# A change to a kernel

A Trainium2 kernel in Tile for eight cores. Each change is traced through the code before it is run; then its result is given, and at the end why.

## The inputs

From the reference program:

~~~python
kernel_name = 'mk_recurrent_d1_jaxref_r4_ee35cf'
_drawn_inputs = setup_float32
def setup_float32(seed: int=0):
    np.random.seed(seed)
    _w = jnp.asarray
    def _L0_attn_setup():
        import jax, jax.numpy as jnp
        import numpy as np
        N_HEADS = 16
        ROPE_BASE = 10000.0
        def _rope(x):
            B, L, H, Dh = x.shape
            half = Dh // 2
            inv_freq = 1.0 / ROPE_BASE ** (jnp.arange(0, half, dtype=jnp.float32) / half)
            ang = jnp.arange(L, dtype=jnp.float32)[:, None] * inv_freq[None, :]
            cos = jnp.concatenate([jnp.cos(ang), jnp.cos(ang)], axis=-1).astype(x.dtype)
            sin = jnp.concatenate([jnp.sin(ang), jnp.sin(ang)], axis=-1).astype(x.dtype)
            cos = cos[None, :, None, :]
            sin = sin[None, :, None, :]
            x1, x2 = (x[..., :half], x[..., half:])
            rot = jnp.concatenate([-x2, x1], axis=-1)
            return x * cos + rot * sin
        key = jax.random.key(0)
        k1, k2, k3 = jax.random.split(key, 3)
        B, L, D = (2, 512, 256)
        x = jax.random.normal(k1, (B, L, D), dtype=jnp.float32)
        w_qkv = jax.random.normal(k2, (3 * D, D), dtype=jnp.float32) * D ** (-0.5)
        w_out = jax.random.normal(k3, (D, D), dtype=jnp.float32) * D ** (-0.5)
        return {'x': x, 'w_qkv': w_qkv, 'w_out': w_out}
    _L0_attn_in = _L0_attn_setup()
    def _L0_ffn_setup():
        import jax, jax.numpy as jnp
        import numpy as np
        B, S, H, E, D = (4, 1024, 256, 8, 64)
        key = jax.random.key(0)
        k0, k1, k2, k3, k4 = jax.random.split(key, 5)
        scale_h = 1.0 / np.sqrt(H)
        scale_d = 1.0 / np.sqrt(D)
        return {'x': jax.random.normal(k0, (B, S, H), dtype=jnp.float32), 'gate_w': jax.random.normal(k1, (E, H), dtype=jnp.float32) * scale_h, 'wg': jax.random.normal(k2, (E, H, D), dtype=jnp.float32) * scale_h, 'wu': jax.random.normal(k3, (E, H, D), dtype=jnp.float32) * scale_h, 'wd': jax.random.normal(k4, (E, D, H), dtype=jnp.float32) * scale_d}
    _L0_ffn_in = _L0_ffn_setup()
    _d = {'L0_attn_x': _L0_attn_in['x'], 'L0_attn_w_qkv': _L0_attn_in['w_qkv'], 'L0_attn_w_out': _L0_attn_in['w_out'], 'L0_ffn_gate_w': _L0_ffn_in['gate_w'], 'L0_ffn_wg': _L0_ffn_in['wg'], 'L0_ffn_wu': _L0_ffn_in['wu'], 'L0_ffn_wd': _L0_ffn_in['wd']}
    _x0 = _d['L0_attn_x']
    _d['L0_attn_x'] = jax.random.normal(jax.random.fold_in(jax.random.key(0), 1), (2, 2048, 256), dtype=_x0.dtype)
    del _x0
    return _d
def setup_float32(seed=0):
    import zlib
    import numpy as np
    out = dict(_drawn_inputs(seed))
    spreads = {}
    factors = {}
    for name, (base, spread) in spreads.items():
        noise = np.random.default_rng([zlib.crc32(name.encode()), seed]).standard_normal(out[name].shape)
        drawn = base * np.exp(spread * noise) if base else spread * noise
        out[name] = jnp.asarray(drawn.astype(out[name].dtype))
    for name, factor in factors.items():
        out[name] = (out[name] * factor).astype(out[name].dtype)
    return out
def setup_inputs():
    return {k: jnp.asarray(v).astype(jnp.bfloat16) for k, v in setup_float32(0).items()}
~~~

## The kernel

This version passes the check below.

~~~python
import numpy as np
import ml_dtypes
import concourse.bass as bass
import concourse.tile as tile
from concourse import mybir
F32 = mybir.dt.float32
BF16 = mybir.dt.bfloat16
ALU = mybir.AluOpType
AF = mybir.ActivationFunctionType
AX = mybir.AxisListType
B, L, D = 2, 2048, 256
H, DH = 16, 16
E, FD = 8, 64
EPS = 1e-5
NCH = 4
RING = 3
RSUM_MIN, RSUM_MAX = 1e-36, 1e25
RUNS = [(0, 0, 512), (1, 0, 512), (2, 0, 256), (3, 0, 256), (2, 256, 256), (3, 256, 128), (3, 384, 64), (3, 448, 64)]
def input_shard_spec():
    return {"L0_attn_x": ("core_a", None, None)}
def _tables():
    half = DH // 2
    inv = (1.0 / np.float32(10000.0) ** (np.arange(half, dtype=np.float32) / half)).astype(np.float32)
    ang = np.arange(L, dtype=np.float32)[:, None] * inv[None, :]
    cos, sin = np.cos(ang), np.sin(ang)
    pos = np.arange(L).reshape(NCH, 128, 4).transpose(0, 2, 1).reshape(-1)
    c8, s8 = cos[pos].T, sin[pos].T
    c16, s16 = np.concatenate([c8, c8]), np.concatenate([s8, s8])
    tk = np.tile(np.concatenate([c16, s16]), (4, 1)).reshape(128, NCH, 512)
    cq = 0.25 * np.tile(np.concatenate([c16, c16]), (4, 1)).reshape(128, NCH, 512)
    sq = 0.25 * np.tile(np.concatenate([s16, s16]), (4, 1)).reshape(128, NCH, 512)
    tk = np.concatenate([tk, tk[:, :3]], axis=1)
    bf = ml_dtypes.bfloat16
    return tk.astype(bf), np.stack([cq, sq], axis=2).astype(bf)
def _expanders():
    keep = np.zeros((16, 16), np.float32)
    rot = np.zeros((16, 16), np.float32)
    for d in range(16):
        keep[d, d] = 1
    for d in range(8):
        rot[d + 8, d] = -1
        rot[d, d + 8] = 1
    out = np.zeros((4, 128, 128), np.float32)
    out[3] = np.eye(128)
    for h in range(4):
        for half in (0, 64):
            r, c = slice(half + h * 16, half + h * 16 + 16), h * 32
            for m, (a, b) in enumerate(((keep, keep), (rot, rot), (keep, rot))):
                out[m, r, c : c + 16] = a
                out[m, r, c + 16 : c + 32] = b
    return np.ascontiguousarray(out.transpose(1, 0, 2)).astype(ml_dtypes.bfloat16)
def _den_rows():
    sel = np.zeros((128, 260), np.float32)
    sel[:, 0:128] = np.eye(128)
    for m in range(128):
        sel[32 * (m // 32) + 16, 128 + m] = 1
    for h in range(4):
        sel[32 * h + 16, 256 + h] = 1
    return sel
def kernel(tc, ins, outs):
    nc = tc.nc
    x = ins["L0_attn_x"]
    wqkv, wout = ins["L0_attn_w_qkv"], ins["L0_attn_w_out"]
    gate, wg, wu, wd = (ins["L0_ffn_" + n] for n in ("gate_w", "wg", "wu", "wd"))
    out = outs[0]
    tk_np, cs_np = _tables()
    tk_d = nc.inline_tensor(tk_np, name="rope_k")
    cs_d = nc.inline_tensor(cs_np, name="rope_q")
    ex_d = nc.inline_tensor(_expanders(), name="expanders")
    sd_d = nc.inline_tensor(_den_rows(), name="den_rows")
    io_d = nc.inline_tensor(np.tile(np.arange(E, dtype=np.float32), (128, 4, 1)), name="iota_e")
    from contextlib import ExitStack
    with ExitStack() as es:
        const = es.enter_context(tc.sbuf_pool(name="const", bufs=1))
        work = es.enter_context(tc.sbuf_pool(name="work", bufs=2))
        pp = es.enter_context(tc.sbuf_pool(name="pp", bufs=6))
        ps_s = es.enter_context(tc.psum_pool(name="ps_s", bufs=RING))
        ps_o = es.enter_context(tc.psum_pool(name="ps_o", bufs=1))
        ps_m = es.enter_context(tc.psum_pool(name="ps_m", bufs=7 - 2 * RING))
        def misc(shape, dtype=F32):
            return ps_m.tile(shape, dtype, tag="m", name="m")
        pid = nc.sync.partition_id()
        xr = [const.tile([128, 4, 256], BF16, name=f"x{c}") for c in range(NCH)]
        w_sb = const.tile([128, 6, 256], BF16, name="w_sb")
        ex_sb = const.tile([128, 4, 128], BF16, name="ex_sb")
        ident = ex_sb[:, 3]
        tk = const.tile([128, NCH, 512], BF16, name="tk")
        cs = const.tile([128, 2, 512], BF16, name="cs")
        def load_x(c, ts=slice(0, 4)):
            off = nc.sync.snap(((pid + c) & 3) * 512)
            nc.sync.dma_start(
                out=xr[c][:, ts, :], in_=x[0, bass.ds(off, 512), :].rearrange("(p t) d -> p t d", t=4)[:, ts, :]
            )
        nc.scalar.dma_start(out=w_sb[:], in_=wqkv[:, :].rearrange("(b p) d -> p b d", p=128))
        load_x(0, slice(0, 2))
        load_x(0, slice(2, 4))
        nc.sync.dma_start(out=ex_sb[:], in_=ex_d[:, :, :])
        load_x(1)
        r = nc.sync.snap(pid & 3)
        nc.sync.dma_start(out=cs[:], in_=cs_d[:, bass.ds(r, 1), :, :].rearrange("p o a n -> p (o a) n"))
        nc.sync.dma_start(out=tk[:], in_=tk_d[:, bass.ds(r, NCH), :])
        for c in range(2, NCH):
            load_x(c)
        wout_sb = const.tile([128, 2, 256], BF16, name="wout_sb")
        nc.sync.dma_start(out=wout_sb[:], in_=wout[:, :].rearrange("(b p) d -> p b d", p=128))
        gate_sb = const.tile([E, 256], BF16, name="gate_sb")
        nc.sync.dma_start(out=gate_sb[:], in_=gate[:, :])
        iota = const.tile([128, 4, E], F32, name="iota")
        nc.sync.dma_start(out=iota[:], in_=io_d[:, :, :])
        selden = const.tile([128, 260], F32, name="selden")
        nc.sync.dma_start(out=selden[:], in_=sd_d[:, :])
        wg_sb = const.tile([128, 2, E, FD], BF16, name="wg_sb")
        wu_sb = const.tile([128, 2, E, FD], BF16, name="wu_sb")
        for kk in range(2):
            for src, dst in ((wg, wg_sb), (wu, wu_sb)):
                nc.sync.dma_start(
                    out=dst[:, kk], in_=src[:, kk * 128 : (kk + 1) * 128, :].rearrange("e p d -> p e d")
                )
        wd_sb = const.tile([128, 4, 256], BF16, name="wd_sb")
        nc.sync.dma_start(
            out=wd_sb[:], in_=wd[:, :, :].rearrange("e d h -> (e d) h").rearrange("(b p) h -> p b h", p=128)
        )
        mhalf = const.tile([128, 4], F32, name="mhalf")
        ones = const.tile([128, 512], BF16, name="ones")
        wx = [const.tile([128, 3, 2, 128], BF16, name=f"wx{g}") for g in range(4)]
        wvT = const.tile([128, 2, 256], BF16, name="wvT")
        woT = const.tile([128, 2, 256], BF16, name="woT")
        gwT = const.tile([128, 2, E], BF16, name="gwT")
        def expand_mm(g, ps, ms=range(3)):
            rows = slice(64 * (g % 2), 64 * (g % 2) + 64)
            for i, m in enumerate(ms):
                for kk in range(2):
                    nc.tensor.matmul(
                        ps[:, i, kk, :],
                        w_sb[rows, g // 2 + (2 if m == 2 else 0), kk * 128 : (kk + 1) * 128],
                        ex_sb[rows, m, :],
                        start=True,
                        stop=True,
                    )
        def expand(g):
            ps = ps_s.tile([128, 2, 512], F32, name="s")
            pv = ps[:].rearrange("p a (m k n) -> p (a m) k n", m=2, k=2)
            expand_mm(g, pv)
            return lambda: act_copy(wx[g][:], pv[:, 0:3])
        def expand_part(g, ms):
            ps = misc([128, len(ms), 2, 128])
            expand_mm(g, ps, ms)
            dve_copy(wx[g][:, ms.start : ms.stop], ps[:])
        def flip_mm(src, extra=0):
            bank = misc([128, 512])
            warm(extra, bank[:])
            ps = bank[:, 0:256].bitcast(BF16).rearrange("p (k n) -> p k n", k=2)
            for kk in range(2):
                for b in range(2):
                    nc.tensor.transpose(
                        ps[:, kk, b * 128 : (b + 1) * 128], src[:, b, kk * 128 : (kk + 1) * 128], ident
                    )
            return ps
        act_copy = lambda o, i: nc.scalar.copy(out=o, in_=i)
        dve_copy = lambda o, i: nc.vector.tensor_copy(out=o, in_=i)
        xnT = [const.tile([128, 2, 512], BF16, name=f"xnT{c}") for c in range(NCH)]
        va_all = const.tile([128, 16, H, 32], BF16, name="va")
        va = [va_all[:, 4 * c : 4 * c + 4] for c in range(NCH)]
        kT_all = const.tile([128, 4, NCH * 512], BF16, name="kT")
        kT = [[kT_all[:, g, c * 512 : c * 512 + 512] for c in range(NCH)] for g in range(4)]
        qT_all = const.tile([128, 4 * 512], BF16, name="qT")
        qT = [qT_all[:, g * 512 : g * 512 + 512] for g in range(4)]
        nmean0 = const.tile([128, 4], F32, name="nmean0")
        sts, mvs, rstds, xns = {}, {}, {}, {}
        def stats(c, ts=range(4)):
            if c not in sts:
                sts[c] = work.tile([128, 4, 6], F32, name="st")
            for t in ts:
                nc.vector.bn_stats(out=sts[c][:, t, :], in_=xr[c][:, t, :])
        def moments(c):
            st = sts.pop(c)
            mv = work.tile([128, 4, 2], F32, name="mv")
            for t in range(4):
                nc.vector.bn_aggr(out=mv[:, t, :], in_=st[:, t, :])
            nmean = work.tile([128, 4], F32, name="nmean")
            nc.vector.tensor_scalar(nmean[:], mv[:, :, 0], -1.0, None, ALU.mult)
            ve = work.tile([128, 4], F32, name="ve")
            rstd = work.tile([128, 4], F32, name="rstd")
            nc.gpsimd.tensor_scalar(ve[:], mv[:, :, 1], 1.0, EPS, ALU.mult, ALU.add)
            nc.gpsimd.tensor_tensor(out=rstd[:], in0=ve[:], in1=mhalf[:], op=ALU.pow)
            nmr = work.tile([128, 4], F32, name="nmr")
            nc.gpsimd.tensor_tensor(out=nmr[:], in0=nmean[:], in1=rstd[:], op=ALU.mult)
            rstds[c] = rstd, nmr
        mv0 = const.tile([128, 4, 2], F32, name="mv0")
        epst = const.tile([128, 1], F32, name="epst")
        mv1 = const.tile([128, 4, 2], F32, name="mv1")
        def stats_moments(c, mv, ts):
            st = work.tile([128, 4, 6], F32, name="st")
            for i, t in enumerate(ts):
                nc.vector.bn_stats(out=st[:, t, :], in_=xr[c][:, t, :])
                if i:
                    nc.vector.bn_aggr(out=mv[:, t - 1, :], in_=st[:, t - 1, :])
            nc.vector.bn_aggr(out=mv[:, ts[-1], :], in_=st[:, ts[-1], :])
        def root(var):
            std = work.tile([128, 4], F32, name="std")
            n = var.shape[1]
            nc.scalar.activation(std[:, 0:n], var, AF.Sqrt, bias=epst[:])
            return std[:, 0:n]
        def one_over(std):
            rstd = work.tile([128, 4], F32, name="rstd")
            nc.vector.reciprocal(rstd[:, 0 : std.shape[1]], std)
            return rstd
        xns[0] = [const.tile([128, 256], BF16, name=f"xn0_{t}") for t in range(4)]
        xns[1] = [const.tile([128, 256], BF16, name=f"xn1_{t}") for t in range(4)]
        nmean1 = const.tile([128, 4], F32, name="nmean1")
        def centred(c, t, rstd, eng=None):
            (eng or nc.gpsimd).tensor_scalar(
                xns[c][t][:], xr[c][:, t, :], (nmean0, nmean1)[c][:, t : t + 1], rstd, ALU.add, ALU.mult
            )
        def normed(c, engines="PPPP"):
            rstd, nmr = rstds.pop(c)
            xns[c] = xn = [const.tile([128, 256], BF16, name=f"xn{c}_{t}") for t in range(4)]
            for t in range(4):
                if engines[t] == "A":
                    nc.scalar.activation(
                        xn[t][:], xr[c][:, t, :], AF.Identity, bias=nmr[:, t : t + 1], scale=rstd[:, t : t + 1]
                    )
                else:
                    (nc.vector if engines[t] == "D" else nc.gpsimd).tensor_scalar(
                        xn[t][:], xr[c][:, t, :], rstd[:, t : t + 1], nmr[:, t : t + 1], ALU.mult, ALU.add
                    )
        def turn_mm(ps, xn, ts):
            for t in ts:
                for kk in range(2):
                    nc.tensor.transpose(
                        ps[:, kk, t * 128 : (t + 1) * 128], xn[t][:, kk * 128 : (kk + 1) * 128], ident
                    )
        def turn(c):
            ps = misc([128, 2, 512], BF16)
            turn_mm(ps, xns.pop(c), range(4))
            dve_copy(xnT[c][:], ps[:])
        def turn_first(spare):
            xn = xns.pop(0)
            ps = [misc([128, 2, 512], BF16), spare[:, 0:512].bitcast(BF16).rearrange("p (k n) -> p k n", k=2)]
            for i in range(2):
                turn_mm(ps[i], xn, (2 * i, 2 * i + 1))
            for i in range(2):
                cols = slice(i * 256, i * 256 + 256)
                dve_copy(xnT[0][:, :, cols], ps[i][:, :, cols])
        def project(dst, g, m, c, cols=slice(0, 512)):
            for kk in range(2):
                nc.tensor.matmul(dst, wx[g][:, m, kk, :], xnT[c][:, kk, cols], start=kk == 0, stop=kk == 1)
        def keys(g, c):
            ps = misc([128, 512])
            project(ps[:], g, 2, c)
            nc.vector.tensor_tensor(out=kT[g][c], in0=ps[:], in1=tk[:, c, :], op=ALU.mult)
        qtmps = {}
        def query_half(g, i):
            if i == 0:
                qtmps[g] = work.tile([128, 2, 512], F32, name="qtmp")
            ps = misc([128, 512])
            project(ps[:], g, i, 0)
            nc.vector.tensor_tensor(out=qtmps[g][:, i], in0=ps[:], in1=cs[:, i, :], op=ALU.mult)
            if i == 1:
                tmp = qtmps.pop(g)
                nc.gpsimd.tensor_tensor(out=qT[g], in0=tmp[:, 0], in1=tmp[:, 1], op=ALU.add)
        def values_mm(ps, c, ts):
            for i, t in enumerate(ts):
                for kk in range(2):
                    nc.tensor.matmul(
                        ps[:, i, :],
                        xnT[c][:, kk, t * 128 : (t + 1) * 128],
                        wvT[:, kk, :],
                        start=kk == 0,
                        stop=kk == 1,
                    )
        def values_out(ps, c, t0, n):
            dve_copy(
                va[c][:, t0 : t0 + n, :, 0:16].rearrange("p t h d -> p (t h) d"),
                ps.rearrange("p t (h d) -> p (t h) d", d=16),
            )
        def values(c, t2):
            ps = misc([128, 2, 256])
            values_mm(ps, c, (2 * t2, 2 * t2 + 1))
            values_out(ps[:], c, 2 * t2, 2)
        xT = const.tile([128, 2, 512], BF16, name="xT")
        oneh = const.tile([128, 4, E], F32, name="oneh")
        gsil = const.tile([128, 4, 256], F32, name="gsil")
        def router0():
            bank = misc([128, 512])
            warm(1, bank[:])
            ps = bank[:, 0:E].bitcast(BF16).rearrange("p (k n) -> p k n", k=2)
            for kk in range(2):
                nc.tensor.transpose(ps[:, kk, :], gate_sb[:, kk * 128 : (kk + 1) * 128], ident[0:E, 0:E])
            dve_copy(gwT[:], ps)
        def router1():
            ps = misc([128, 2, 512], BF16)
            for t in range(4):
                for kk in range(2):
                    nc.tensor.transpose(
                        ps[:, kk, t * 128 : (t + 1) * 128], xr[0][:, t, kk * 128 : (kk + 1) * 128], ident
                    )
            dve_copy(xT[:], ps[:])
        def router2():
            ps = misc([128, 5, E])
            for kk in range(2):
                nc.tensor.matmul(ps[:, 4, :], ones[:, 0:128], gwT[:, kk, :], start=kk == 0, stop=kk == 1)
            for t in range(4):
                for kk in range(2):
                    nc.tensor.matmul(
                        ps[:, t, :],
                        xT[:, kk, t * 128 : (t + 1) * 128],
                        gwT[:, kk, :],
                        start=kk == 0,
                        stop=kk == 1,
                    )
            raw = work.tile([128, 5, E], F32, name="raw")
            dve_copy(raw[:], ps[:])
            lg = work.tile([128, 4, E], F32, name="lg")
            for t in range(4):
                nc.vector.scalar_tensor_tensor(
                    out=lg[:, t, :],
                    in0=raw[:, 4, :],
                    scalar=nmean0[:, t : t + 1],
                    in1=raw[:, t, :],
                    op0=ALU.mult,
                    op1=ALU.add,
                )
            mx = work.tile([128, 4], F32, name="mx")
            nc.vector.tensor_reduce(out=mx[:], in_=lg[:], axis=AX.X, op=ALU.max)
            eq = work.tile([128, 4, E], F32, name="eq")
            nc.vector.tensor_tensor(
                out=eq[:], in0=lg[:], in1=mx[:].unsqueeze(2).to_broadcast([128, 4, E]), op=ALU.is_equal
            )
            nc.vector.scalar_tensor_tensor(
                out=eq[:], in0=eq[:], scalar=-float(E), in1=iota[:], op0=ALU.mult, op1=ALU.add
            )
            nc.vector.tensor_reduce(out=mx[:], in_=eq[:], axis=AX.X, op=ALU.min)
            nc.vector.tensor_tensor(
                out=oneh[:], in0=eq[:], in1=mx[:].unsqueeze(2).to_broadcast([128, 4, E]), op=ALU.is_equal
            )
        rgs, its, itTs = {}, {}, {}
        def expert_in(t, w):
            ps = misc([128, E, FD])
            for kk in range(2):
                nc.tensor.matmul(ps[:], xnT[0][:, kk, t * 128 : (t + 1) * 128], w[:, kk], start=kk == 0, stop=kk == 1)
            return ps
        def expert0(t):
            pg = expert_in(t, wg_sb)
            rgs[t] = rg = work.tile([128, E, FD], BF16, name="rg")
            nc.vector.scalar_tensor_tensor(
                out=rg[:],
                in0=pg[:],
                scalar=0.0,
                in1=oneh[:, t, :].unsqueeze(2).to_broadcast([128, E, FD]),
                op0=ALU.max,
                op1=ALU.mult,
            )
        def expert1(t):
            pu = expert_in(t, wu_sb)
            rg = rgs.pop(t)
            ru = work.tile([128, E, FD], BF16, name="ru")
            nc.vector.tensor_tensor(out=ru[:], in0=rg[:], in1=pu[:], op=ALU.mult)
            its[t] = it = work.tile([128, E * FD], BF16, name="it")
            nc.gpsimd.tensor_tensor(
                out=it[:], in0=ru[:].rearrange("p e d -> p (e d)"), in1=rg[:].rearrange("p e d -> p (e d)"), op=ALU.mult
            )
        def expert2(t0):
            ps = misc([128, 2, 4, 128], BF16)
            for i in range(2):
                it = its.pop(t0 + i)
                for b in range(4):
                    nc.tensor.transpose(ps[:, i, b, :], it[:, b * 128 : (b + 1) * 128], ident)
            itTs[t0] = itT = work.tile([128, 2, 4, 128], BF16, name="itT")
            dve_copy(itT[:], ps[:])
        ymoe = const.tile([128, 4, 256], F32, name="ymoe")
        def expert3(t0):
            itT = itTs.pop(t0)
            py = misc([128, 2, 256])
            for i in range(2):
                for b in range(4):
                    nc.tensor.matmul(py[:, i, :], itT[:, i, b, :], wd_sb[:, b, :], start=b == 0, stop=b == 3)
            dve_copy(ymoe[:, t0 : t0 + 2, :], py[:])
        def silu():
            th = const.tile([128, 4, 256], F32, name="th")
            nc.scalar.activation(th[:], ymoe[:], AF.Tanh, scale=0.5)
            nc.vector.scalar_tensor_tensor(
                out=gsil[:], in0=th[:], scalar=1.0, in1=ymoe[:], op0=ALU.add, op1=ALU.mult
            )
        attT_all = const.tile([128, 2 * 512], BF16, name="attT")
        attT = [attT_all[:, m * 512 : m * 512 + 512] for m in range(2)]
        atts = const.tile([128, 2, 4, 2, 4, 16], BF16, name="atts")
        qab = const.tile([128, 2, 512], BF16, name="qab")
        def score_mm(s, g, q0, qw, banks, j, qs=None):
            qs = qs or [qT[g]]
            for n, q in enumerate(qs):
                for b, (kts, h) in enumerate(banks):
                    rows = slice(32 * h, 32 * h + 32)
                    c, t = divmod(kts[j], 4)
                    nc.tensor.matmul(
                        s[:, b, j * qw : (j + 1) * qw],
                        kT[g][c][rows, t * 128 : (t + 1) * 128],
                        q[rows, q0 : q0 + qw],
                        start=n == 0,
                        stop=n == len(qs) - 1,
                    )
        def exp_tile(s):
            p = pp.tile([128, 2, 512], BF16, name="p")
            nc.scalar.activation(p[:], s[:], AF.Exp)
            return p
        def mix_mm(o, p, g, q0, qw, banks, j):
            cols = slice(q0, q0 + qw) if g == 0 else slice(0, qw)
            for b, (kts, h) in enumerate(banks):
                c, t = divmod(kts[j], 4)
                nc.tensor.matmul(
                    o[32 * h : 32 * h + 32, cols],
                    va[c][:, t, 4 * g + h, :],
                    p[:, b, j * qw : (j + 1) * qw],
                    start=kts[j] == 0 and (g, q0) != (0, 256),
                    stop=kts[j] == 15,
                    tile_position=(0, 32 * h),
                )
        def mix_turned(o, p, g, qw, banks, j):
            for b, (kts, h) in enumerate(banks):
                c, t = divmod(kts[j], 4)
                p0 = 64 * (h // 2)
                nc.tensor.matmul(
                    o[p0 : p0 + 64, h % 2, :],
                    p[:, b, j * qw : (j + 1) * qw],
                    va[c][:, t, 4 * g + h, :],
                    start=(kts[j], h % 2) == (0, 0),
                    stop=(kts[j], h % 2) == (15, 1),
                    tile_position=(0, p0),
                )
        oTs = {}
        rsum = const.tile([128, 4, 4, 4], F32, name="rsum")
        safe = const.tile([128, 8], BF16, name="safe")
        def in_range_few(i, rd):
            rows, n = slice(0, rd.shape[0]), rd.shape[1]
            hi = work.tile([128, n], F32, name="hi")
            nc.vector.tensor_scalar(hi[rows], rd, RSUM_MAX, None, ALU.is_le)
            nc.vector.scalar_tensor_tensor(
                out=safe[rows, i : i + n], in0=rd, scalar=RSUM_MIN, in1=hi[rows], op0=ALU.is_ge, op1=ALU.mult
            )
        def in_range():
            hi = work.tile([128, 1], F32, name="hi")
            lo = work.tile([128, 1], F32, name="lo")
            rd = rsum[:].rearrange("p g t h -> p (g t h)")
            nc.vector.tensor_reduce(out=hi[:], in_=rd, axis=AX.X, op=ALU.max)
            nc.vector.tensor_reduce(out=lo[:], in_=rd, axis=AX.X, op=ALU.min)
            nc.vector.tensor_scalar(hi[:], hi[:], RSUM_MAX, None, ALU.is_le)
            nc.vector.scalar_tensor_tensor(
                out=safe[:, 0:1], in0=lo[:], scalar=RSUM_MIN, in1=hi[:], op0=ALU.is_ge, op1=ALU.mult
            )
        def close_copy(o, g, q0, qw):
            oTs[g, q0] = oT = work.tile([128, qw], F32, name="oT")
            dve_copy(oT[:], o)
        def close_div(g, q0, qw, extra=0):
            oT = oTs.pop((g, q0))
            nq, n = max(qw // 128, 1), min(qw, 128)
            rows = slice(0, n)
            bank = misc([128, 512])[:]
            warm(extra, bank)
            ps = bank[rows, 0 : nq * 128].rearrange("p (t h d) -> p t h d", t=nq, h=4)
            for t in range(nq):
                nc.tensor.transpose(
                    ps[:, t].rearrange("p h d -> p (h d)"), oT[:, t * 128 : t * 128 + n], selden[:, 0:128]
                )
            rd = rsum[rows, g, q0 // 128 : q0 // 128 + nq, :]
            nc.vector.reciprocal(rd, ps[:, :, :, 16])
            nc.vector.tensor_tensor(
                out=atts[rows, g // 2, q0 // 128 : q0 // 128 + nq, g % 2],
                in0=ps[:, :, :, 0:16],
                in1=rd.unsqueeze(3).to_broadcast([n, nq, 4, 16]),
                op=ALU.mult,
            )
            return rd
        def close_turn(m, q0, qw, extra=0):
            bank = misc([128, 512])[:]
            warm(extra, bank)
            ps = bank[:, 0:256].bitcast(BF16)
            n = min(qw, 128)
            for t in range(max(qw // 128, 1)):
                nc.tensor.transpose(
                    ps[:, t * 128 : t * 128 + n],
                    atts[0:n, m, q0 // 128 + t].rearrange("p g h d -> p (g h d)"),
                    ident[0:n, 0:n],
                )
            dve_copy(attT[m][:, q0 : q0 + qw], ps[:, 0:qw])
        def turn_half():
            bank = misc([128, 512])[:]
            warm(2, bank)
            ps = bank[0:64, 0:32].bitcast(BF16)
            rows = slice(64, 128)
            nc.tensor.transpose(
                ps, atts[rows, 1, 3, 0].rearrange("p h d -> p (h d)"), ident[rows, rows], tile_position=(64, 0)
            )
            dve_copy(attT[1][0:64, 448:512], ps)
        def close_last(o):
            rd = work.tile([128, 2], F32, name="rd2")
            nc.vector.reciprocal(rd[:], o[:, :, 16])
            at = work.tile([128, 2, 16], BF16, name="at")
            nc.vector.tensor_tensor(
                out=at[:], in0=o[:, :, 0:16], in1=rd[:].unsqueeze(2).to_broadcast([128, 2, 16]), op=ALU.mult
            )
            in_range_few(1, rd[:])
            ps = ps_s.tile([128, 2, 1024], BF16, tag="s", name="s")
            for p0 in (0, 64):
                rows, c0 = slice(p0, p0 + 64), 64 + p0 // 2
                nc.tensor.transpose(
                    ps[c0 : c0 + 32, 0, 0:64],
                    at[rows].rearrange("p h d -> p (h d)"),
                    ident[rows, rows],
                    tile_position=(p0, c0),
                )
            dve_copy(attT[1][64:128, 448:512], ps[64:128, 0, 0:64])
        fin = [const.tile([128, nt, 256], BF16, name=f"fin{i}") for i, nt in enumerate((2, 1, 1))]
        fin.append(const.tile([128, 1, 264], BF16, name="fin3"))
        pys = {}
        def out_mm(q0, n, ms=range(2)):
            t, p0 = divmod(q0, 128)
            for m in ms:
                nc.tensor.matmul(
                    pys[t][p0 : p0 + n],
                    attT[m][:, q0 : q0 + n],
                    woT[:, m, :],
                    start=m == 0,
                    stop=m == 1,
                    tile_position=(0, p0),
                )
        def out_sum(q0, n):
            t, rows = q0 // 128, slice(q0 % 128, q0 % 128 + n)
            i, k = {0: (0, 0), 128: (0, 1), 256: (1, 0), 384: (2, 0), 448: (3, 0)}[q0]
            sg = work.tile([128, 256], BF16, name="sg")
            nc.vector.tensor_tensor(out=sg[rows], in0=pys[t][rows], in1=gsil[rows, t, :], op=ALU.mult)
            nc.vector.tensor_tensor(out=fin[i][rows, k, 0:256], in0=sg[rows], in1=xr[0][rows, t, :], op=ALU.add)
        def finish(q0, n, extra=0):
            bank = misc([128, 512])
            warm(extra, bank[:])
            pys[q0 // 128] = bank[:, 0:256]
            out_mm(q0, n)
            out_sum(q0, n)
        every = [const.tile([128, 8, 256 * nt], BF16, name=f"every{i}") for i, nt in enumerate((2, 1, 1))]
        every.append(const.tile([128, 8, 264], BF16, name="every3"))
        def gather():
            parts = []
            for i, (q0, qw) in enumerate(((0, 256), (256, 128), (384, 64), (448, 64))):
                t0, nt = q0 // 128, max(1, qw // 128)
                rows = slice(q0 % 128, q0 % 128 + min(qw, 128))
                mine = fin[i][rows].rearrange("p t d -> p (t d)")
                parts.append((every[i][rows], mine, rows, slice(t0, t0 + nt)))
            with tc.collective(
                replica_groups=[list(range(8))], shared_outs=[dst for dst, _, _, _ in parts], sems=len(parts)
            ) as cc:
                for sem, (dst, mine, _, _) in zip(cc.sems, parts):
                    cc.remote_dma_broadcast_einops(dst, mine, remote_sem=sem, repeat="R p f -> S p R f")
                for sem, (dst, _, _, _) in zip(cc.sems, parts):
                    cc.wait_inc(sem, 16, acquire=[dst])
            for dst, _, rows, ts in parts:
                nt = ts.stop - ts.start
                nc.sync.dma_start(
                    out=out[:, :, :].rearrange("b (r p t) d -> p (b r) t d", r=4, t=4)[rows, :, ts, :],
                    in_=dst[:, :, 0 : nt * 256].rearrange("p r (t d) -> p r t d", d=256),
                )
        hmask = const.tile([128, 4], F32, name="hmask")
        at_all = const.tile([128, 2 * 4 * 128], BF16, name="at_all")
        def slow_head(qs, ks, vs):
            ss = [ps_s.tile([128, 2, 512], F32, name="s") for _ in range(2)]
            nmx = work.tile([128, 3], F32, name="nmx")
            for c in range(NCH):
                nc.tensor.matmul(
                    ss[c // 2][:, c % 2, :], qs[:], ks[:, c * 512 : c * 512 + 512], start=True, stop=True
                )
            for j in range(2):
                nc.vector.tensor_reduce(
                    out=nmx[:, j : j + 1], in_=ss[j][:].rearrange("p a n -> p (a n)"), axis=AX.X, op=ALU.max
                )
            nc.vector.tensor_tensor(out=nmx[:, 2:3], in0=nmx[:, 0:1], in1=nmx[:, 1:2], op=ALU.max)
            nc.vector.tensor_scalar(nmx[:, 2:3], nmx[:, 2:3], -1.0, None, ALU.mult)
            o = ps_o.tile([128, 32], F32, tag="o", name="o")
            for j in range(2):
                p = pp.tile([128, 2, 512], BF16, name="p")
                nc.scalar.activation(p[:], ss[j][:], AF.Exp, bias=nmx[:, 2:3])
                pt = misc([128, 8, 128], BF16)
                for k in range(8):
                    nc.tensor.transpose(pt[:, k, :], p[:, k // 4, (k % 4) * 128 : (k % 4) * 128 + 128], ident)
                pts = work.tile([128, 8, 128], BF16, name="pts")
                dve_copy(pts[:], pt[:])
                for k in range(8):
                    kt = 8 * j + k
                    nc.tensor.matmul(o[:], pts[:, k, :], vs[:, kt, :], start=kt == 0, stop=kt == 15)
            rd = work.tile([128, 1], F32, name="rd1")
            nc.vector.reciprocal(rd[:], o[:, 16:17])
            at = work.tile([128, 16], BF16, name="at1")
            nc.vector.tensor_scalar(at[:], o[:, 0:16], rd[:], None, ALU.mult)
            return at
        def slow_path():
            with tc.For_i(0, 64, 1) as i:
                qs = work.tile([128, 128], BF16, name="qs")
                ks = work.tile([128, NCH * 512], BF16, name="ks")
                vs = work.tile([128, 16, 32], BF16, name="vs")
                nc.gpsimd.tensor_tensor(
                    out=qs[:],
                    in0=qT_all[:, bass.ds((i & 60) * 32, 128)],
                    in1=hmask[:, bass.ds(i & 3, 1)].to_broadcast([128, 128]),
                    op=ALU.mult,
                )
                nc.gpsimd.tensor_copy(
                    out=ks[:], in_=kT_all[:].rearrange("p g n -> p (g n)")[:, bass.ds((i & 48) * 128, NCH * 512)]
                )
                nc.gpsimd.tensor_copy(
                    out=vs[:],
                    in_=va_all[:].rearrange("p t h d -> p t (h d)")[:, :, bass.ds((i & 48) * 8 + (i & 3) * 32, 32)],
                )
                at = slow_head(qs, ks, vs)
                nc.gpsimd.tensor_copy(
                    out=at_all[:, bass.ds((i & 32) * 16 + (i & 12) * 32 + (i & 16) * 4 + (i & 3) * 16, 16)], in_=at[:]
                )
            with tc.For_i(0, 8, 1) as i:
                at = work.tile([128, 128], BF16, name="at2")
                nc.gpsimd.tensor_copy(out=at[:], in_=at_all[:, bass.ds(i * 128, 128)])
                ps = misc([128, 128], BF16)
                nc.tensor.transpose(ps[:], at[:], ident)
                turned = work.tile([128, 128], BF16, name="turned")
                dve_copy(turned[:], ps[:])
                nc.gpsimd.tensor_copy(out=attT_all[:, bass.ds(i * 128, 128)], in_=turned[:])
            for q0, n in ((0, 128), (128, 128), (256, 128), (384, 64), (448, 64)):
                finish(q0, n)
            gather()
        def later(f, *args):
            return lambda: f(*args)
        def warm(n, ps=None):
            if ps is None:
                ps = misc([128, 512])[:]
            for _ in range(n):
                nc.tensor.matmul(ps, ones[:, 0:128], ones[:], start=True, stop=True)
        ET = mybir.EngineType
        es.enter_context(tc.manual_schedule(engines={ET.PE, ET.DVE, ET.Pool, ET.Activation}))
        nc.gpsimd.memset(ones[:], 1.0)
        nc.gpsimd.memset(epst[:], EPS)
        nc.gpsimd.memset(mhalf[:], -0.5)
        nc.gpsimd.memset(rsum[:, 3, 3, :], 1.0)
        nc.gpsimd.memset(safe[:], 1.0)
        for c in range(NCH):
            nc.gpsimd.memset(va[c][:, :, :, 16:32], 1.0)
        junk = const.tile([128, 2], F32, name="junk")
        nc.scalar.activation(junk[:, 0:1], epst[:], AF.Sqrt)
        warm(9)
        copies = [expand(0), expand(1)]
        wv_ps = flip_mm(w_sb[:, 4:6, :])
        stats_moments(0, mv0, range(4))
        std = root(mv0[:, :, 1])
        nc.gpsimd.tensor_scalar(nmean0[:], mv0[:, :, 0], -1.0, 0.0, ALU.mult, ALU.add)
        act_copy(wvT[:], wv_ps)
        spare = ps_s.tile([128, 1024], F32, tag="s", name="s")
        warm(3, spare[:, 0:512])
        for f in copies:
            f()
        stats_moments(1, mv1, range(1))
        rstd = one_over(std)
        for t in range(4):
            centred(0, t, rstd[:, t : t + 1], nc.vector if t < 3 else None)
        turn_first(spare)
        stats_moments(1, mv1, range(1, 2))
        std = root(mv1[:, 0:2, 1])
        nc.scalar.activation(junk[:, 1:2], epst[:], AF.Exp)
        nc.gpsimd.tensor_scalar(nmean1[:, 0:2], mv1[:, 0:2, 0], -1.0, 0.0, ALU.mult, ALU.add)
        def rope(dst, ps, table):
            nc.vector.tensor_tensor(out=dst, in0=ps, in1=table, op=ALU.mult)
        halves = [slice(0, 256), slice(256, 512)]
        qps = [ps_s.tile([128, 2, 512], F32, name="s") for _ in range(2)]
        kps = [misc([128, 256])[:], qps[1][:, 1, 0:256]]
        for i, cols in enumerate(halves):
            for m, ps in enumerate((qps[i][:, 0, 0:256], qps[i][:, 0, 256:512], kps[i])):
                project(ps, 0, m, 0, cols)
        for i, cols in enumerate(halves):
            for m in range(2):
                rope(qab[:, m, cols], qps[i][:, 0, m * 256 : m * 256 + 256], cs[:, m, cols])
            rope(kT[0][0][:, cols], kps[i], tk[:, 0, cols])
            if i == 0:
                rstd = one_over(std)
                for t in range(2):
                    centred(1, t, rstd[:, t : t + 1])
        def chunk1():
            stats_moments(1, mv1, range(2, 4))
            nc.gpsimd.tensor_scalar(nmean1[:, 2:4], mv1[:, 2:4, 0], -1.0, 0.0, ALU.mult, ALU.add)
            ve = work.tile([128, 4], F32, name="ve")
            rstd = work.tile([128, 4], F32, name="rstd")
            nc.gpsimd.tensor_scalar(ve[:, 0:2], mv1[:, 2:4, 1], 1.0, EPS, ALU.mult, ALU.add)
            nc.gpsimd.tensor_tensor(out=rstd[:, 0:2], in0=ve[:, 0:2], in1=mhalf[:, 0:2], op=ALU.pow)
            for t in range(2):
                centred(1, 2 + t, rstd[:, t : t + 1])
        def wo_flip():
            nc.vector.tensor_scalar(woT[:], flip_mm(wout_sb, 2), 0.5, None, ALU.mult)
        def k(g, c):
            return later(keys, g, c)
        def q(g, i):
            return later(query_half, g, i)
        def v(c, t2):
            return later(values, c, t2)
        def e(n, t):
            return later((expert0, expert1, expert2, expert3)[n], t)
        def n(c):
            return later(turn, c)
        def div(*args):
            return later(close_div, *args)
        def back(*args):
            return later(close_turn, *args)
        hot = later(warm, 2)
        def fin_mm(q0):
            return later(finish, q0, 128, 1)
        side = [[n(1), v(0, 1)], [k(0, 1), k(1, 0)], [v(1, 0)], [n(2)], [v(1, 1)], [k(0, 2)], [n(3)], [v(2, 0)]]
        side += [[k(0, 3)], [v(2, 1)], [q(1, 0)], [v(3, 0)], [q(1, 1)], [v(3, 1)], [k(1, 1)], [router0, router1]]
        x2a, x3a = (later(expand_part, g, range(2)) for g in (2, 3))
        x2b, x3b = (later(expand_part, g, range(2, 3)) for g in (2, 3))
        side += [[div(0, 0, 512, 2)], [x2a], [router2, x2b], [k(1, 2)], [k(1, 3)], [wo_flip, x3b], [e(0, 0)], [e(1, 0)]]
        side += [[q(2, 0)], [q(2, 1)], [e(0, 1)], [k(2, 0)], [x3a], [k(2, 1)], [k(2, 2)], [k(2, 3)]]
        side += [[div(1, 0, 512)], [q(3, 0)], [q(3, 1)], [e(1, 1)], [k(3, 0)], [k(3, 1)], [e(0, 2)], [k(3, 2)]]
        side += [[div(2, 0, 256, 2)], [e(2, 0)], [k(3, 3)], [e(1, 2)], [e(0, 3)], [e(1, 3)], [e(3, 0)], [e(2, 2)]]
        side += [[div(3, 0, 256, 2)], [back(1, 0, 256, 4)], [e(3, 2)], [back(0, 0, 512, 2)]]
        side += [[fin_mm(0)], [fin_mm(128)], [hot], [hot]]
        side += [[div(2, 256, 256, 2)], [turn_half], [hot], [div(3, 256, 128, 2)]]
        tiles = []
        for g, q0, qw in RUNS:
            nkb = 512 // qw
            tl = [
                (g, q0, qw, [(list(range(m * nkb, (m + 1) * nkb)), h) for h in (hh, hh + 1)])
                for m in range(16 // nkb)
                for hh in (0, 2)
            ]
            if g == 0:
                tl[0:4] = [(0, qh, 256, [([0, 1], h) for h in (hh, hh + 1)]) for qh in (0, 256) for hh in (0, 2)]
            if q0 == 448:
                tl = [(*t[:3], [(t[3][0][0], h) for h in hs]) for t, hs in zip(tl, ((0, 2), (1, 3), (0, 2), (1, 3)))]
            tiles += [(*t, i == 0, i >= len(tl) - 2) for i, t in enumerate(tl)]
        def tail1():
            in_range()
            in_range_few(3, close_div(3, 384, 64, 2)[:, 0])
        def tail2():
            pys[3] = misc([128, 256])
            out_mm(384, 64)
            out_mm(448, 64, (0,))
            out_sum(384, 64)
        o = None
        side += [[fin_mm(256)], [tail1], [], []]
        scored = {}
        def score(ids):
            ids = [i for i in ids if i < len(tiles)]
            for i in ids:
                scored[i] = ps_s.tile([128, 2, 512], F32, name="s")
            for i in ids:
                g, q0, qw, banks, _, _ = tiles[i]
                for j in range(512 // qw):
                    score_mm(scored[i], g, q0, qw, banks, j, [qab[:, 0], qab[:, 1]] if i < 5 else None)
        score([0, 1])
        chunk1()
        values(0, 0)
        score([2])
        nc.gpsimd.tensor_tensor(out=qT[0], in0=qab[:, 0], in1=qab[:, 1], op=ALU.add)
        stats(2, range(2))
        for i in range(0, len(tiles), 2):
            b = i // 2
            g, q0, qw, banks, opens, closes = tiles[i]
            p = [exp_tile(scored.pop(i)), exp_tile(scored.pop(i + 1))]
            if b == 52:
                silu()
            score([i + 3, i + 4])
            if b == 60:
                close_turn(1, 256, 128)
            if b == 62:
                close_turn(1, 384, 64)
            if opens:
                o = ps_o.tile([128, qw if b else 512] if b < 62 else [128, 2, 32], F32, tag="o", name="o")[:]
            if b < 62:
                for j in range(512 // qw):
                    for kk in range(2):
                        mix_mm(o, p[kk], g, q0, qw, tiles[i + kk][3], j)
            else:
                for kk in range(2):
                    for j in range(512 // qw):
                        mix_turned(o, p[kk], g, qw, tiles[i + kk][3], j)
                    if (b, kk) == (62, 0):
                        tail2()
            if closes and b < 63:
                close_copy(o, g, q0, qw)
            for f in side[b]:
                f()
            if b == 0:
                stats(2, (2, 3))
                moments(2)
                normed(2)
            if b == 1:
                stats(3)
                moments(3)
                normed(3)
                nc.gpsimd.memset(hmask[:], 0.0)
                for h in range(4):
                    nc.gpsimd.memset(hmask[32 * h : 32 * h + 32, h : h + 1], 1.0)
        close_last(o)
        count = ps_s.tile([128, 2, 512], F32, name="s")
        nc.tensor.matmul(count[:, 0, 0:8], ones[:, 0:128], safe[:], start=True, stop=True)
        out_mm(448, 64, (1,))
        nc.vector.tensor_scalar(fin[3][64:128, 0, 256:264], count[64:128, 0, 0:8], 127.5, None, ALU.is_ge)
        out_sum(448, 64)
        gather()
        worst = const.tile([128, 1], BF16, name="worst")
        nc.vector.tensor_reduce(out=worst[64:128], in_=every[3][64:128, :, 256:264], axis=AX.XY, op=ALU.min)
        nc.tensor.matmul(count[0:1, 1, 0:1], worst[64:128], ones[64:128, 0:1], start=True, stop=True)
        unsafe = const.tile([128, 1], mybir.dt.int32, name="unsafe")
        nc.vector.tensor_scalar(unsafe[0:1], count[0:1, 1, 0:1], 63.5, None, ALU.is_lt)
        flag = nc.values_load(unsafe[0:1], min_val=0, max_val=1)
        with tc.If(flag > 0, preferred_fallthrough_block=False):
            slow_path()
~~~

## The check

Each version is built for the chip and then run in the instruction-level simulator with its race detector on. The run must end, and the outputs must be finite and agree with the reference within bounds. A version can fail by a data race, a semaphore race, a deadlock, NaN or inf, wrong values, a read of memory that it has not written, or a refusal by the build. The simulator fills memory that was never written with NaN and refuses most reads of bytes that still belong to an earlier tile. Tile gives a tile its slot at its first write; tiles of one tag take their slots in the order in which the code first writes them, while other ready work may be reordered; a deadlock over slots is found when the kernel is built.

## Change 1, to the kernel above

~~~diff
--- before.py
+++ after.py
@@ -683,8 +683,9 @@
             rstd = work.tile([128, 4], F32, name="rstd")
             nc.gpsimd.tensor_scalar(ve[:, 0:2], mv1[:, 2:4, 1], 1.0, EPS, ALU.mult, ALU.add)
             nc.gpsimd.tensor_tensor(out=rstd[:, 0:2], in0=ve[:, 0:2], in1=mhalf[:, 0:2], op=ALU.pow)
+            stats(2, range(2))
             for t in range(2):
-                centred(1, 2 + t, rstd[:, t : t + 1])
+                centred(1, 2 + t, rstd[:, t : t + 1], nc.vector)
         def wo_flip():
             nc.vector.tensor_scalar(woT[:], flip_mm(wout_sb, 2), 0.5, None, ALU.mult)
         def k(g, c):
@@ -704,8 +705,8 @@
         hot = later(warm, 2)
         def fin_mm(q0):
             return later(finish, q0, 128, 1)
-        side = [[n(1), v(0, 1)], [k(0, 1), k(1, 0)], [v(1, 0)], [n(2)], [v(1, 1)], [k(0, 2)], [n(3)], [v(2, 0)]]
-        side += [[k(0, 3)], [v(2, 1)], [q(1, 0)], [v(3, 0)], [q(1, 1)], [v(3, 1)], [k(1, 1)], [router0, router1]]
+        side = [[n(1)], [k(0, 1), v(0, 1)], [v(1, 0)], [n(2)], [v(1, 1)], [k(0, 2)], [n(3)], [v(2, 0)]]
+        side += [[k(0, 3)], [v(2, 1)], [q(1, 0)], [v(3, 0)], [q(1, 1)], [v(3, 1)], [k(1, 0), k(1, 1)], [router0, router1]]
         x2a, x3a = (later(expand_part, g, range(2)) for g in (2, 3))
         x2b, x3b = (later(expand_part, g, range(2, 3)) for g in (2, 3))
         side += [[div(0, 0, 512, 2)], [x2a], [router2, x2b], [k(1, 2)], [k(1, 3)], [wo_flip, x3b], [e(0, 0)], [e(1, 0)]]
@@ -752,7 +753,6 @@
         values(0, 0)
         score([2])
         nc.gpsimd.tensor_tensor(out=qT[0], in0=qab[:, 0], in1=qab[:, 1], op=ALU.add)
-        stats(2, range(2))
         for i in range(0, len(tiles), 2):
             b = i // 2
             g, q0, qw, banks, opens, closes = tiles[i]
~~~

### Trace

1. The hunks in order.
 - `chunk1` gains `stats(2, range(2))`. It touches tag `st` in `work` (2 slots) and reads `xr[2]`.
 - Both `centred` calls in `chunk1` move from Pool to `nc.vector`. They write `xns[1][2]` and `xns[1][3]`.
 - `side`: `v(0, 1)` goes from entry 0 to entry 1, writing `va[0]` t 2..3. `k(1, 0)` goes from entry 1 to entry 14, writing `kT[1][0]`. Both use the single misc PSUM slot (`bufs=7 - 2 * RING` = 1).
 - `stats(2, range(2))` after `score([2])` is removed.

2. Does the moved `stats(2, ...)` disturb tag `st`? In `chunk1` the order is the `st` of `stats_moments(1, mv1, range(2, 4))`, then `sts[2]`. Nothing between the old and new places makes an `st`, so the order of first writes is unchanged. `if c not in sts` lets `stats(2, (2, 3))` at b = 0 continue the same tile, and `moments(2)` pops it. The bytes of `xr[2]` come from `load_x(2)`, queued on sync before any of this. No cycle arises, since that load waits on nothing DVE does later.

3. Is the vector `centred` legal, and can it stall DVE for ever? Its scalars are `nmean1[:, t:t+1]` and `rstd`, both F32 [128,1]; the Trainium skill (VectorE: DVE Perf Modes) asks that two such scalars share a dtype, and they do. All operands start at partition 0. Pool writes `nmean1[:, 2:4]`, `ve` and the power before the call; of DVE's results they need only `mv1`, which DVE wrote earlier. Pool's preceding work, `centred(1, 0..1)`, needs the earlier `one_over`, also already issued on DVE. Tile supplies the cross-engine waits. `rstd` keeps its tile order, and its slot's older tile was last read by `centred(0, ...)`. No stall.

4. Does `v(0, 1)` still precede its readers? For g = 0, `tl[0:4]` covers key tiles 0 and 1, so b = 0 and b = 1 read only `va[0]` t 0 and 1. Tiles 4 and 5 (b = 2) have kts [2] and read t 2; b = 3 reads t 3. Entry 1 runs at the end of b = 1, so t 2..3 is written in time. `k(0, 1)` stays in entry 1; tile 8, the first with key tile 4, is scored at b = 2 through `score([i + 3, i + 4])` = 7, 8. That closes.

5. Does `k(1, 0)` still precede its readers? Counting `side`: entries 0..7 are the first line; entry 8 is `k(0, 3)`, 10 `q(1, 0)`, 12 `q(1, 1)`, 13 `v(3, 1)`, and 14 is `[k(1, 0), k(1, 1)]`. RUNS[0] has qw 512, nkb 1, so 16 × 2 = 32 tiles; replacing four by four keeps 32. Tile 32 is therefore the first of `(1, 0, 512)`, with kts [0], heads 0 and 1.

6. When is tile 32 scored? At b = 14, i = 28, and `score([i + 3, i + 4])` is `score([31, 32])`. Within the iteration this call stands before the mixes and before `for f in side[b]: f()`. For tile 32, `score_mm` uses c = 0, t = 0 and takes `kT[g][c][rows, t * 128 : (t + 1) * 128]` = `kT[1][0]` rows 0..63, columns 0..127, as stationary operand.

7. Has anything written those bytes by then? The only `kT` writes are `rope(kT[0][0][:, cols], ...)` and `keys`. By the score at b = 14, `keys` has run for (0,1), (0,2) and (0,3) only, all g = 0. `kT_all` is a const tile with no memset, so the g = 1 columns have never been written. PE is under `manual_schedule`, and the score is traced ahead of the later write; Tile's dependency there is a write after a read, which puts `keys(1, 0)` behind the bad read rather than ahead of it.

8. Remaining places: `qT[1]` is finished in entry 12, so the moving operand is present. `k(1, 1)` in entry 14 precedes tile 40, scored at b = 18. Two `keys` in one entry take the misc slot in turn, each released by its DVE multiply. Neither is a fault.

9. Weighing: the certain fault, on every schedule, is that tile 32's score matmul reads never-written `kT[1][0]`. The simulator's fill there is NaN, so NaN scores and exponentials would be the consequence, second to the read itself. No race or deadlock is met earlier. The forecast is a read of unwritten memory at b = 14.

Verdict before the run: it reads memory that it has not written, or goes out of bounds (chance of passing: 2 in 100).

### Result

The version read memory that it had not written, or went out of bounds.

~~~text
concourse.bass_interp.WorkerFailure: Worker process crashed during simulation: 1 (exit code 1), 2 (exit code 1), 3 (exit code 1), 4 (exit code 1), 5 (exit code 1), 6 (exit code 1), 7 (exit code 1), 8 (exit code 1)
Worker 1 raised RuntimeError: Attempt to read data for sbuf tensor kT_161 (id: 35) accessed memory that's uninitialized
(The other workers' errors are in this exception's `raised`, and on stderr.)
~~~

## Trying a fix

Step 7 found this fault: `kT_161` in worker 1's message is the tile named `kT`, read by tile 32's score at b = 14. `keys(1, 0)` must stand in entry 13 or earlier; entry 13 is the latest, so it keeps the postponement.

~~~diff
--- before.py
+++ after.py
@@ -707,5 +707,5 @@
             return later(finish, q0, 128, 1)
         side = [[n(1)], [k(0, 1), v(0, 1)], [v(1, 0)], [n(2)], [v(1, 1)], [k(0, 2)], [n(3)], [v(2, 0)]]
-        side += [[k(0, 3)], [v(2, 1)], [q(1, 0)], [v(3, 0)], [q(1, 1)], [v(3, 1)], [k(1, 0), k(1, 1)], [router0, router1]]
+        side += [[k(0, 3)], [v(2, 1)], [q(1, 0)], [v(3, 0)], [q(1, 1)], [v(3, 1), k(1, 0)], [k(1, 1)], [router0, router1]]
         x2a, x3a = (later(expand_part, g, range(2)) for g in (2, 3))
         x2b, x3b = (later(expand_part, g, range(2, 3)) for g in (2, 3))
~~~

Entry 13 runs at the end of b = 13, so `keys(1, 0)` writes all of `kT[1][0]` before `score([31, 32])` at b = 14. `v(3, 1)` stays ahead of the mix of key tile 14, and `k(1, 1)` ahead of tile 40. The single misc slot passes from `values` to `keys` after its copy. The remaining risk is a second fault in the moved `stats` or vector `centred`, whose operands and slot order look sound. Chance of passing: 95 in 100.

The patched version passed the check.

The run confirms that `keys(1, 0)` in entry 13 stands early enough; the patched version was not run on a chip. The patch cures the fault and adds no order beyond the need. It gives up one entry of postponement for `k(1, 0)` and the pairing with `k(1, 1)`. The moved `stats(2, range(2))`, the vector `centred` and the later `v(0, 1)` passed only together, so none is proven alone.

## Why change 1 failed

The rule comes from the code: `score([i + 3, i + 4])` stands before `for f in side[b]: f()`, so a `keys` call must sit in an entry before the iteration that scores its first tile. The passing kernel had `k(1, 0)` in entry 1, thirteen iterations ahead of that score.

A chip would be harmed too (not run): by code order tile 32 would be scored from leftover SBUF bytes, and those scores enter the softmax sums of heads 0 and 1 of that group.

The trace in hindsight. Steps 5 to 7 decided it, and their counts hold: entry 14 for `k(1, 0)`, tile 32 scored at b = 14, and the score call standing before the side work. The message gives the tensor but not the instruction. The repair moves `k(1, 0)` alone, and tile 32 is the only tile scored from `kT[1][0]` before entry 14 runs.

To carry over. When a producer moves to a later entry of a software-pipelined schedule, compute the iteration in which its first consumer is issued, including the look-ahead, and check whether that issue stands before or after the entry's own work in the loop body.
